# A change to a kernel

A Trainium2 kernel in raw Bass. Each change is traced through the code before it is run; then its result is given, and at the end why.

## The inputs

From the reference program:

~~~python
kernel_name = 'mk_adaln_d2_jaxref_r8_4f40ed'
~~~

The reference program's inputs, by name, type and shape:

~~~text
L0_attn_x: float32 [16, 512, 128]
L0_attn_w_attn: float32 [128, 384]
L0_attn_w_proj: float32 [128, 128]
L0_ffn_W_r: float32 [128, 128]
L0_ffn_W_k: float32 [128, 128]
L0_ffn_W_v: float32 [128, 128]
L0_ffn_mu_r: float32 [128]
L0_ffn_mu_k: float32 [128]
L0_c: float32 [16, 128]
L0_wmod: float32 [128, 768]
L1_attn_Wq: float32 [128, 128]
L1_attn_Wk: float32 [128, 128]
L1_attn_Wv: float32 [128, 128]
L1_attn_Wg: float32 [128, 128]
L1_attn_Wo: float32 [128, 128]
L1_attn_gn_w: float32 [128]
L1_attn_gn_b: float32 [128]
L1_ffn_Wqkv: float32 [384, 128]
L1_ffn_bqkv: float32 [384]
L1_ffn_Wo: float32 [128, 128]
L1_ffn_bo: float32 [128]
L1_ffn_g1: float32 [128]
L1_ffn_be1: float32 [128]
L1_ffn_g2: float32 [128]
L1_ffn_be2: float32 [128]
L1_ffn_Wg: float32 [8, 128]
L1_ffn_W1: float32 [8, 128, 512]
L1_ffn_b1: float32 [8, 512]
L1_ffn_W2: float32 [8, 512, 128]
L1_ffn_b2: float32 [8, 128]
L1_c: float32 [16, 128]
L1_wmod: float32 [128, 768]
~~~

## The kernel

This version passes the check below. Parts that the changes do not touch are left out, as marked.

~~~python
from contextlib import ExitStack
import concourse.bass as bass
from concourse import mybir
F32 = mybir.dt.float32
I32 = mybir.dt.int32
U32 = mybir.dt.uint32
ALU = mybir.AluOpType
ACT = mybir.ActivationFunctionType
AX = mybir.AxisListType
B, T, C = 16, 512, 128
P = 128
TPB = T // P
NT = B * TPB
H, D = 16, 8
# ... lines 15 to 18 left out
E, DF = 8, 512
FC = DF // P
SLOTS = 71
CAP = B * T + P
TO, RS, MR, XO, GO = P, P + 1, P + 2, P + 3, 2 * P + 3
ROW = 3 * P + 3
# ... lines 25 to 30 left out
def wait(e, sem, value):
    if isinstance(value, int) and value <= 0:
        return
    e.wait_ge(sem, value)
def clamp(v, link, out, x, tmp):
    link(v.scalar_tensor_tensor(out=tmp[0], in0=x, scalar=-1.0, in1=x, op0=ALU.mult, op1=ALU.max))
    link(v.tensor_scalar(tmp[1], x, 0.0, 2.0, ALU.is_ge, ALU.mult))
    link(v.tensor_scalar(tmp[0], tmp[0], GATE_MIN, None, ALU.max))
    link(v.scalar_tensor_tensor(out=out, in0=tmp[1], scalar=-1.0, in1=tmp[0], op0=ALU.add, op1=ALU.mult))
def linked(v, chain):
    count = [0]
    def link(ins):
        count[0] += 1
        ins.then_inc(chain, 1)
        v.wait_ge(chain, count[0])
    return link
def prologue(nc, A, K):
    with ExitStack() as ctx:
        sb = lambda n, s, d=F32: ctx.enter_context(nc.sbuf_tensor(n, s, d))
        sem = lambda n: ctx.enter_context(nc.semaphore(n))
# ... lines 51 to 61 left out
        chain, zset, stats = sem("chain0"), sem("zset"), sem("stats0")
# ... lines 63 to 157 left out
def attention(nc, A, K, layer):
# ... lines 159 to 164 left out
    with ExitStack() as ctx:
        sb = lambda n, s, d=F32: ctx.enter_context(nc.sbuf_tensor(f"a{layer}_{n}", s, d))
        sem = lambda n: ctx.enter_context(nc.semaphore(f"a{layer}_{n}"))
        pb = lambda n: ctx.enter_context(nc.psum_tensor(f"a{layer}_{n}", [P, 512], F32))
        pS = [pb(f"pS{c}") for c in range(3)]
        pR, pT, pQ, pI, pO = pb("pR"), pb("pT"), pb("pQ"), pb("pI"), pb("pO")
# ... lines 171 to 198 left out
        xn_ready, xn_T, hT_ready = sem("xn_ready"), sem("xn_T"), sem("hT_ready")
# ... lines 200 to 221 left out
        def pair(b, u, d):
            if isinstance(b, int) and not 0 <= 2 * b + u + d < NP:
                return None
            return b + (u + d) // 2, (u + d) % 2
# ... lines 226 to 229 left out
        def act_normalise(act, b, t):
            wait(act, xn_T, 4 * b - 3 + t)
            act.activation(xn[:, t, :], tile(K.X, 4 * b + t), ACT.Identity, bias=column(K.nmr, 4 * b + t),
                           scale=column(K.rstd, 4 * b + t)).then_inc(xn_ready, 1)
# ... lines 234 to 239 left out
        def act_modulate(act, b):
# ... lines 241 to 244 left out
            act.activation(hT[:, :], pT[:, :], ACT.Identity, bias=column(K.mod[:, sh, :], b),
                           scale=column(K.mod[:, scl, :], b)).then_inc(hT_ready, 1)
# ... lines 247 to 302 left out
        def pool_kv(pool, b, u):
# ... lines 304 to 308 left out
            rows = vv[:, t:t + 2, :, :].rearrange("p t h j -> p (t h) j")
# ... lines 310 to 372 left out
        def act_yT(act, b, u, k=0):
# ... lines 374 to 378 left out
            else:
                act.wait_ge(y_T, n + 1)
                wait(act, yT_ready, n)
                act.activation(yaff[:, :], pI[:, YT:YT + 2 * P], ACT.Identity, bias=K.cols[:, GN_B:GN_B + 1],
                               scale=K.cols[:, GN_W:GN_W + 1]).then_inc(aff_done, 1)
# ... lines 384 to 410 left out
        def vec_sum(v, b, t):
# ... lines 412 to 414 left out
            rows = D
            if t > 0:
                v.wait_ge(inter_ready, 3 * b + t)
                rows = D + 1
# ... lines 419 to 436 left out
        def vec_var(v, b, u):
            n = 2 * b + u
            v.wait_ge(sq_done, n + 1)
            wait(v, sd_done, n)
            v.tensor_reduce(vs[:, :], sq[:, :, :].rearrange("p t (h j) -> p (t h) j", h=H), AX.X, ALU.add)\
             .then_inc(var_done, 1)
# ... lines 443 to 488 left out
        def read_gates(e, l0, l1, done):
            rows = A["xs"][16 * l0:16 * l1, :].rearrange("(a r) f -> a (r f)", a=1).to_broadcast([P, 16 * P * (l1 - l0)])
# ... lines 491 to 496 left out
        def vec_stats(v, b, u, k):
            v.wait_ge(x_done, 2 * b + u + 1)
            tile_stats(v, K, K.X, 4 * b + 2 * u + k, bn_done)
# ... lines 500 to 507 left out
        def pe_step(pe, b, u, first=False):
# ... lines 509 to 566 left out
        def act_step(act, b, u, phase, ahead=True):
            ta, tb, more = 2 * u, 2 * u + 1, known(b, 1)
            cur, last, back = pair(b, u, 0), pair(b, u, -1), pair(b, u, -2)
# ... lines 570 to 623 left out
        def vec_step(v, b, u):
            ta, tb, more = 2 * u, 2 * u + 1, known(b, 1)
            cur, last, ready = pair(b, u, 0), pair(b, u, -1), pair(b, u, -2)
            out, done = pair(b, u, -3), pair(b, u, -4)
# ... lines 628 to 690 left out
        def pool_step(pool, b, u, phase):
            last, out, ahead = pair(b, u, -1), pair(b, u, -3), pair(b, u, 1)
# ... lines 693 to 888 left out
def token_shift_ffn(nc, A, K):
    with ExitStack() as ctx:
        sb = lambda n, s, d=F32: ctx.enter_context(nc.sbuf_tensor(f"f_{n}", s, d))
        sem = lambda n: ctx.enter_context(nc.semaphore(f"f_{n}"))
        pb = lambda n: [ctx.enter_context(nc.psum_tensor(f"f_{n}{i}", [P, 512], F32)) for i in range(2)]
# ... lines 894 to 898 left out
        xn_ready, xn_T, h_ready, col_zero = sem("xn_ready"), sem("xn_T"), sem("h_ready"), sem("col_zero")
# ... lines 900 to 906 left out
        prep_in, prep_set, rows_ps, rows_ready, prep_ps, prep_done = (
# ... lines 908 to 919 left out
        def act_h(act, b, p):
            act.wait_ge(xn_T, 4 * b + 4)
            wait(act, xr_ready, b - 1)
            act.activation(h[:, p, 1:T + 1], pT[p][:, :], ACT.Identity, bias=K.mod[:, SB0, ds(b, 1)],
                           scale=K.mod[:, CB0, ds(b, 1)]).then_inc(h_ready, 1)
# ... lines 925 to 984 left out
        def vec_stats(v, b):
            for t in range(TPB):
                tile_stats(v, K, K.X, 4 * b + t, bn_done)
# ... lines 988 to 991 left out
        def pe_rows(pe):
# ... lines 993 to 995 left out
            for e in range(E):
                at = 32 * (e % 4)
# ... lines 998 to 1046 left out
        def there(b):
            return not isinstance(b, int) or 0 <= b < B
# ... lines 1049 to 1066 left out
        def vec_step(v, s, p):
            if there(s + 1):
                vec_mix(v, s + 1, 1 - p)
            if there(s - 1):
                vec_gate(v, s - 1, 1 - p)
            if there(s - 2):
                vec_stats(v, s - 2)
            if there(s - 1):
                vec_residual(v, s - 1, 1 - p)
# ... lines 1076 to 1080 left out
        def run(e, step, between=None):
            step(e, 0, 0)
            if between:
                between(e)
            step(e, 1, 1)
            for i in range(1, B // 2 - 2):
                step(e, 2 * i, 0)
                step(e, 2 * i + 1, 1)
            for s in range(B - 4, B + 1):
                step(e, s, s % 2)
        with nc.Block() as block:
            @block.tensor
            def _(pe):
# ... lines 1094 to 1097 left out
                run(pe, pe_step, between=pe_router)
            @block.scalar
            def _(act):
# ... lines 1101 to 1106 left out
                run(act, act_step)
            @block.vector
            def _(v):
# ... lines 1110 to 1115 left out
                run(v, vec_step, between=vec_router)
                v.wait_ge(x_done, B)
                vec_stats(v, B - 1)
            @block.gpsimd
            def _(pool):
                pool.tensor_copy(bv_rep[:, :], K.cols[:, BV:BV + 1].to_broadcast([P, P])).then_inc(prep_set, 1)
                pool.tensor_copy(be1[:, :], K.cols[:, BE1:BE1 + 1].to_broadcast([P, P])).then_inc(prep_set, 1)
                pool.tensor_scalar(wg1[:, :], K.wg8[:, :], K.cols[:, G1:G1 + 1], None, ALU.mult).then_inc(prep_set, 1)
                b2 = K.w1[:, :, DF + FC:]
                pool.wait_ge(rstd_ready, 2)
                pool.tensor_tensor(b2, b2, K.rows[:, 1, :].unsqueeze(1).to_broadcast([P, E, P]), ALU.add).then_inc(b2_done, 1)
# ... lines 1127 to 1130 left out
                run(pool, pool_step)
            @block.sync
            def _(sp):
                sp.dma_start(bo_row[:, :], A["L1_ffn_bo"].rearrange("(a n) -> a n", a=1).to_broadcast([P, P])).then_inc(bo_in, 16)
# ... lines 1135 to 1137 left out
def attend_and_route(nc, A, K, slot_row, expert):
    G = NT // 4
    left = sorted(set(nc.released_uncleared_semaphores) - set(K.cleared))
    UG, RG, VG = 7, 6, 5
    with ExitStack() as ctx:
        sb = lambda n, s, d=F32: ctx.enter_context(nc.sbuf_tensor(f"m_{n}", s, d))
        sem = lambda n: ctx.enter_context(nc.semaphore(f"m_{n}"))
        pb = lambda n: ctx.enter_context(nc.psum_tensor(f"m_{n}", [P, 512], F32))
        pT, pq, pk, pS, pO = (pb(n) for n in ("pT", "pq", "pk", "pS", "pO"))
        rows_ps = ctx.enter_context(nc.psum_tensor("m_rows_ps", [P, 3 * 512], F32))
# ... lines 1148 to 1154 stand in the diff
        span = lambda r, n: slice(4 * (groups(r)[0] % n), 4 * (groups(r)[0] % n) + tiles(r))
        xn = sb("xn", [P, 4, P])
        U, S = sb("U", [P, 4 * UG, P]), sb("S", [P, 4 * RG, ROW])
# ... lines 1158 to 1163 left out
        pc, ax = sb("pc", [P, 2, 16, 32]), K.ax
        oT = sb("oT", [P, 4 * P])
        x_in = [sem(f"x_in{g}") for g in range(G)]
        stats, var_ready, std_ready, rstd_ready = sem("stats"), sem("var"), sem("std"), sem("rstd")
        xn_ready, h1_ready, h_ready = sem("xn_ready"), sem("h1_ready"), sem("h_ready")
        h_T, hT_ready, q_ps, k_ps, v_ps = sem("h_T"), sem("hT_ready"), sem("q_ps"), sem("k_ps"), sem("v_ps")
        q_ready, kc_ready, v_ready = sem("q_ready"), sem("kc_ready"), sem("v_ready")
        kx_in, ax_in = [sem(f"kx_in{i}") for i in range(2)], [sem(f"ax_in{i}") for i in range(2)]
        s_ps, mx_ready, sm_ready, ex_ready = sem("s_ps"), sem("mx_ready"), sem("sm_ready"), sem("ex_ready")
        sum_ready, rc_ready, pn_ready, pc_ready = sem("sum_ready"), sem("rc_ready"), sem("pn_ready"), sem("pc_ready")
        o_ps, oT_ready, w_ps, u_ready, bn_done = sem("o_ps"), sem("oT_ready"), sem("w_ps"), sem("u_ready"), sem("bn_done")
        gate_done, xb_ready, mask_ready, lg_ready = sem("gate_done"), sem("xb_ready"), sem("mask_ready"), sem("lg_ready")
        before, ones, steps = (sb(n, [P, P]) for n in ("before", "ones", "steps"))
        tie, caps, ids = sb("tie", [P, E]), sb("caps", [P, E]), sb("ids", [P, NT])
# ... lines 1178 to 1184 stand in the diff
        fill_i, fill_t, pad_at = (sb(n, [P, E], I32) for n in ("fill_i", "fill_t", "pad_at"))
# ... lines 1186 to 1198 stand in the diff
        flat = lambda t: t[:, :, :].rearrange("p a b -> p (a b)")
        over = lambda row: row.unsqueeze(1).to_broadcast([P, 4, P])
        by_e = lambda t, n: t.unsqueeze(2).to_broadcast([P, n, E])
        ring = lambda g: slice(4 * (g % RG), 4 * (g % RG) + 4)
        pair = lambda r: span(r, RG)
        half = lambda r: span(r, 4)
# ... lines 1205 to 1208 left out
        def act_stats(act, part, n):
            act.wait_ge(var_ready, 5 * part + 4)
            act.activation(K.std[:, n], K.var[:, n], ACT.Ln, bias=K.eps[:, 0:1], scale=1.0 / P).then_inc(ln_ready, 1)
            act.wait_ge(ln_ready, part + 1)
            act.activation(K.rstd[:, n], K.std[:, n], ACT.Exp, scale=-0.5).then_inc(std_ready, 1)
        def vec_x_var(v, part, n):
# ... lines 1215 to 1218 left out
            v.scalar_tensor_tensor(out=K.std[:, n], in0=K.diff[:, n], scalar=P / 4.0, in1=K.diff[:, n],
                                   op0=ALU.mult, op1=ALU.mult).then_inc(var_ready, 1)
# ... lines 1221 to 1223 left out
        def vec_x_offset(v, part, n):
            v.wait_ge(std_ready, part + 1)
            v.wait_ge(var_ready, 5 * part + 5)
            v.scalar_tensor_tensor(out=K.nmr[:, n], in0=K.diff[:, n], scalar=-0.5, in1=K.rstd[:, n],
                                   op0=ALU.mult, op1=ALU.mult).then_inc(rstd_ready, 1)
        def act_xn(act, g):
            wait(act, h1_ready, g)
            wait(act, rstd_ready, sum(1 for _, lo, hi in PARTS.values() if g >= lo))
            for t in range(4):
                act.activation(xn[:, t, :], K.X[:, ds(4 * g + t, 1), :].rearrange("p a f -> p (a f)"), ACT.Identity,
                               bias=K.nmr[:, ds(4 * g + t, 1)], scale=K.rstd[:, ds(4 * g + t, 1)]).then_inc(xn_ready, 1)
        def pool_scale(pool, g):
            pool.wait_ge(xn_ready, 4 * g + 4)
            wait(pool, h_T, g - UG + 1)
            wait(pool, u_ready, g - UG + 1)
            pool.tensor_tensor(U[:, held(g), :], xn[:, :, :], over(K.tab[:, 1, :]), ALU.mult).then_inc(h1_ready, 1)
# ... lines 1240 to 1250 stand in the diff
            for t in range(4):
                mm = pe.transpose(pT[:, t * P:(t + 1) * P], U[:, 4 * (g % UG) + t, :], K.ident[:, :])
            mm.then_inc(h_T, 1)
        def act_hT(act, g):
            act.wait_ge(h_T, g + 1)
            wait(act, v_ps, g)
            act.activation(hT[:, :], pT[:, :], ACT.Copy).then_inc(hT_ready, 1)
        def pe_qk(pe, g):
            pe.wait_ge(hT_ready, g + 1)
            wait(pe, q_ready, g)
            pe.matmul(pq[:, :], K.W[:, W_FQ, :], hT[:, :], start=True, stop=True).then_inc(q_ps, 1)
# ... lines 1262 to 1270 stand in the diff
            mm.then_inc(v_ps, 1)
        def act_q(act, g):
            act.wait_ge(q_ps, g + 1)
            wait(act, s_ps, g - 1)
# ... lines 1275 to 1280 left out
        def sp_kx(sp, g):
            sp.wait_ge(kc_ready, g + 1)
            wait(sp, s_ps, g - 1)
            for hd in range(FH):
                rows = slice(32 * hd, 32 * hd + 32)
                sp.dma_start(kx[rows, g % 2, hd, :], kc[rows, g % 2, :]).then_inc(kx_in[g % 2], 16)
        def act_v(act, g):
            act.wait_ge(v_ps, g + 1)
            wait(act, o_ps, g - VG + 1)
            wait(act, lg_ready, g - VG + 1)
            act.activation(v_[:, g % VG, :, :], pv, ACT.Copy).then_inc(v_ready, 1)
        def pe_scores(pe, g):
# ... lines 1293 to 1299 stand in the diff
            pe.wait_ge(kx_in[g % 2], 64 * (g // 2 + 1))
            for t in range(4):
                for c in range(4):
                    at = t * P + 32 * c
                    mm = pe.matmul(pS[32 * c:32 * c + 32, t * P:(t + 1) * P].rearrange("p (h s) -> p h s", h=FH),
                                   qT[:, g % 2, at:at + 32], kx[:, g % 2, :, at:at + 32], start=False, stop=True,
                                   skip_group_check=True)
            mm.then_inc(s_ps, 1)
        def vec_max(v, g):
            v.wait_ge(s_ps, g + 1)
            v.tensor_reduce(mx[:, :], pS[:, :].rearrange("p (a s) -> p a s", s=32), AX.X, ALU.max).then_inc(mx_ready, 1)
        def vec_shift(v, g):
            v.wait_ge(mx_ready, g + 1)
            wait(v, ex_ready, g)
            v.tensor_tensor(sm[:, :, :], pS[:, :].rearrange("p (a s) -> p a s", s=32),
                            mx[:, :].unsqueeze(2).to_broadcast([P, 16, 32]), ALU.subtract).then_inc(sm_ready, 1)
        def act_exp(act, g):
            act.wait_ge(sm_ready, g + 1)
            wait(act, pn_ready, g)
            act.activation(flat(ex), flat(sm), ACT.Exp, scale=float(FD) ** -0.5).then_inc(ex_ready, 1)
        def vec_total(v, g):
            v.wait_ge(ex_ready, g + 1)
            wait(v, rc_ready, g)
            v.tensor_reduce(sm_sum[:, :], ex[:, :, :], AX.X, ALU.add).then_inc(sum_ready, 1)
        def vec_reciprocal(v, g):
# ... lines 1325 to 1331 stand in the diff
            wait(v, pc_ready, g)
            v.tensor_tensor(pn[:, :, :], ex[:, :, :], rc.unsqueeze(2).to_broadcast([P, 16, 32]),
                            ALU.mult).then_inc(pn_ready, 1)
        def vec_transpose(v, g):
            v.wait_ge(pn_ready, g + 1)
# ... lines 1337 to 1353 stand in the diff
                    mm = pe.matmul(pO[32 * hd:32 * hd + 32, t * P:(t + 1) * P].rearrange("p (c s) -> p c s", c=4),
                                   v_[:, g % VG, t, 32 * hd:32 * hd + 32], ax[:, g % 2, :, at:at + 32],
                                   start=True, stop=True, skip_group_check=True)
            mm.then_inc(o_ps, 1)
        def act_o(act, g):
            act.wait_ge(o_ps, g + 1)
            wait(act, w_ps, g)
            act.activation(oT[:, :], pO[:, :], ACT.Identity, bias=K.cols[:, BVO:BVO + 1]).then_inc(oT_ready, 1)
        def pe_out(pe, g):
            pe.wait_ge(oT_ready, g + 1)
            pe.wait_ge(v_ready, min(g + 4, G))
# ... lines 1365 to 1368 left out
            mm.then_inc(w_ps, 1)
        def vec_u(v, g):
            v.wait_ge(w_ps, g + 1)
# ... lines 1372 to 1374 left out
            v.tensor_tensor(S[:, ring(g), 0:P], pU[:, :, 0:P], U[:, held(g), :], ALU.add).then_inc(u_ready, 1)
        def vec_logits(v, g):
            v.wait_ge(w_ps, g + 1)
            v.wait_ge(v_ready, g + 1)
# ... lines 1379 to 1394 stand in the diff
                act.wait_ge(tab_in, 5 * 16)
# ... lines 1396 to 1429 stand in the diff
            if r == 0:
                pe.wait_ge(tab_in, 5 * 16)
# ... lines 1432 to 1451 stand in the diff
        def pool_row(pool, g, t):
            if t == 0:
                pool.wait_ge(dest_ready, unit(g) + 1)
                pool.wait_ge(place_done, g + 1)
                pool.wait_ge(rstd_done, unit(g) + 1)
                pool.wait_ge(mr_done, unit(g) + 1)
                pool.wait_ge(u_ready, g + 1)
                pool.wait_ge(xb_in[g % RG], 16 * (g // RG + 1))
                pool.wait_ge(gate_in[g % RG], 16)
            at = 4 * (g % 2) + t
            pool.indirect_dma_start(out=A["ys"], out_offset=bass.IndirectOffsetOnAxis(ap=dest[:, g // 2 % 2, at:at + 1], axis=0),
                                    in_=S[:, 4 * (g % RG) + t, :], in_offset=None, bounds_check=E * CAP - 1, oob_is_err=False)\
                .then_inc(rows_out[g % RG], 16)
        def act_scale_w1(act, e):
            act.activation(K.w1[:, e, 0:DF], K.w1[:, e, 0:DF], ACT.Identity, scale=K.cols[:, G1:G1 + 1]).then_inc(scaled, 1)
        def there(g):
            return 0 <= g < G
# ... lines 1469 to 1474 stand in the diff
            if there(s - 1):
                pe_values(pe, s - 1)
            if there(s + 3):
# ... lines 1478 to 1486 stand in the diff
                act_xn(act, s + 4)
            if there(s + 2):
                act_q(act, s + 2)
                act_k(act, s + 2)
            if there(s):
# ... lines 1492 to 1509 stand in the diff
                act_scale_w1(act, s)
            if 0 <= s < RG:
                act.dma_start(S[:, ring(s), GO:], K.gw[:, :].unsqueeze(1).to_broadcast([P, 4, P])).then_inc(gate_in[s], 16)
# ... lines 1513 to 1583 stand in the diff
            for s in range(-4, G + 5):
                if s in before:
                    before[s]()
                step(e, s)
        with nc.Block() as block:
            @block.sync
            def _(sp):
                xs = A["xs"].rearrange("(g n p) f -> g p n f", p=P, n=4)
                for g in range(4, G):
                    sp.dma_start(K.X[:, 4 * g:4 * g + 4, :], xs[g]).then_inc(x_in[g], 16)
# ... lines 1594 to 1596 left out
                sp.dma_start(tie[:, :], A["k_tie"]).then_inc(tab_in, 16)
                sp.dma_start(ids[:, :], A["k_ids"]).then_inc(tab_in, 16)
                def sp_xb(sp, g):
                    sp.wait_ge(xb_ready, g + 1)
                    if g >= RG:
                        sp.wait_ge(rows_out[g % RG], 64 * (g // RG))
                    sp.dma_start(S[:, ring(g), XO:GO], K.X[:, 4 * g:4 * g + 4, :]).then_inc(xb_in[g % RG], 16)
                def sp_step(sp, s):
                    if there(s + 2):
                        sp_kx(sp, s + 2)
# ... lines 1607 to 1613 stand in the diff
                    write_pad(sp, e)
                sp.wait_ge(pads_out, 16 * (E + SLOTS - NT))
                sp.wait_ge(tab_in, 5 * 16)
            @block.tensor
            def _(pe):
                run(pe, pe_step)
                pe.wait_ge(pos_read, 9)
                pe.matmul(sums, ones[:, :], upto[:, :, 8], start=True, stop=True).then_inc(sum_ps, 1)
            @block.scalar
            def _(act):
                act.preload_act_table_set("natural_log_exp_and_others")
                run(act, act_step)
                act.wait_ge(pads_ready, 3)
                for e in range(1, E, 2):
                    write_pad(act, e)
# ... lines 1629 to 1638 stand in the diff
                    link(v.memset(reset[:, :, :], 1.0))
                    link(v.memset(reset[:, :, 0:1], 0.0))
                    link(v.tensor_copy(hot[:, :, 0], caps[:, :]))
                def after_step(k):
                    for g in range(3):
                        v.wait_ge(xb_in[g], 16)
# ... lines 1645 to 1651 stand in the diff
                v.tensor_copy(pad_at[:, :], filled).then_inc(pads_ready, 1)
                link(v.scalar_tensor_tensor(out=count_, in0=caps[:, :], scalar=-float(P), in1=filled,
                                            op0=ALU.mult, op1=ALU.add))
# ... lines 1655 to 1657 left out
                link(v.tensor_tensor_scan(ends, ones[:, 0:E], fill, 0.0, ALU.mult, ALU.add))
                link(v.tensor_scalar(spare, fill, -1.0, float(CAP), ALU.mult, ALU.add))
                link(v.tensor_tensor(beyond, ends.unsqueeze(1).to_broadcast([P, SLOTS, E]),
                                     steps[:, 0:SLOTS].unsqueeze(2).to_broadcast([P, SLOTS, E]), ALU.is_le))
                link(v.tensor_reduce(expf, beyond, AX.X, ALU.add))
                link(v.tensor_scalar(expf, expf, float(E - 1), None, ALU.min))
                link(v.tensor_copy(expert[:, :], expf))
                link(v.tensor_tensor(beyond, beyond, spare.unsqueeze(1).to_broadcast([P, SLOTS, E]),
                                     ALU.mult))
                link(v.tensor_reduce(jump, beyond, AX.X, ALU.add))
                link(v.tensor_tensor(slot_row[:, :], jump, steps[:, 0:SLOTS], ALU.add))
            @block.gpsimd
            def _(pool):
                pool.tensor_copy(mask[:, :], K.mask[:, :]).then_inc(mask_ready, 1)
                pool.memset(ones[:, :], 1.0).then_inc(ones_set, 1)
                run(pool, pool_step)
                clear_semaphores(pool, left)
                for i in range(RG):
                    pool.wait_ge(rows_out[i], 64 * ((G - 1 - i) // RG + 1))
def run_experts(nc, A, K, slot_row, expert, out):
    ROWS = 20
    with ExitStack() as ctx:
        sb = lambda n, s, d=F32: ctx.enter_context(nc.sbuf_tensor(f"x_{n}", s, d))
        sem = lambda n: ctx.enter_context(nc.semaphore(f"x_{n}"))
        pb = lambda n: ctx.enter_context(nc.psum_tensor(f"x_{n}", [P, 512], F32))
        pT, pA, pB, pZ = ([pb(f"{n}{i}") for i in range(2)] for n in ("pT", "pA", "pB", "pZ"))
        yl, yn, o = sb("yl", [P, ROWS, ROW]), sb("yn", [P, 6, P]), sb("o", [P, 4, P])
        place = sb("place", [P, SLOTS], U32)
# ... lines 1686 to 1693 left out
        yb_ready, u_ready, bn_ready, mv_ready, sd_ready, rs_ready, tm_ready, o_ready = (
            sem(n) for n in ("yb_ready", "u_ready", "bn_ready", "mv_ready", "sd_ready", "rs_ready", "tm_ready", "o_ready"))
        half = FC // 2 * P
# ... lines 1697 to 1701 left out
        def sp_rows(sp, j):
            at = sp.value_load(slot_row[0:1, j:j + 1], min_val=0, max_val=E * CAP + P * (SLOTS - NT - 1))
# ... lines 1704 to 1707 left out
            sp.dma_start(yl[:, j % ROWS, :], A["ys"][ds(at, P), :]).then_inc(y_in[j % ROWS], 16)
        def act_yn(act, j):
# ... lines 1710 to 1713 left out
            act.activation(yn[:, j % 6, :], yl[:, r, 0:P], ACT.Identity, bias=yl[:, r, MR:MR + 1],
                           scale=yl[:, r, RS:RS + 1]).then_inc(yn_ready, 1)
# ... lines 1716 to 1730 left out
        def vec_yg(v, j):
            v.wait_ge(yn_ready, j + 1)
            wait(v, u_ready, j - 3)
            v.tensor_tensor(yb[:, j % 4, :], yn[:, j % 6, :], K.rows[:, 0, :], ALU.mult).then_inc(yg_ready, 1)
# ... lines 1735 to 1754 left out
        def vec_h(v, j):
            v.wait_ge(h_ps, j + 1)
            wait(v, z_ps, j - 1)
            for c in range(2):
                a = v.tensor_scalar(hT[:, j % 2, half + c * P:half + (c + 1) * P], pB[j % 2][:, c * P:(c + 1) * P],
# ... lines 1760 to 1807 left out
        def pool_places(pool, r):
            n, at = min(4, SLOTS - 4 * r), 4 * r % ROWS
# ... lines 1810 to 1932 left out
        sb = lambda n, s, d=F32: ctx.enter_context(nc.sbuf_tensor(n, s, d))
        sem = lambda n: ctx.enter_context(nc.semaphore(n))
        K.X = sb("X", [P, NT, P])
# ... lines 1936 to 1941 left out
        K.bo, K.rows, K.mask = sb("bo", [P, P]), sb("rows", [P, 4, P]), sb("mask", [2, P + 32])
        K.kx, K.ax = sb("kx", [P, 2, FH, 4 * P]), sb("ax", [P, 2, 4, 4 * P])
        K.wv, K.wo, K.c8 = sb("wv", [P, PE_]), sb("wo", [P, PE_]), sb("c8", [P, E])
# ... lines 1945 to 1949 left out
        K.raw = lambda i: scratch[:, i * P:(i + 1) * P]
# ... lines 1951 to 1971 left out
def kernel(**inputs):
# ... lines 1973 to 1977 left out
    for name in _INS:
        a = np.ascontiguousarray(inputs[name])
        arrays[f"in_{name}_dram"] = a
        A[name] = nc.dram_tensor(f"in_{name}_dram", a.shape, mybir.dt.from_np(a.dtype), kind="ExternalInput").ap()
    for name, a in constants().items():
        arrays[f"in_{name}_dram"] = a
        A[name] = nc.dram_tensor(f"in_{name}_dram", a.shape, mybir.dt.from_np(a.dtype), kind="ExternalInput").ap()
    A["xs"] = nc.dram_tensor("xs", (B * T, C), F32, kind="Internal").ap()
    A["ys"] = nc.dram_tensor("ys", (E * CAP + (SLOTS - NT) * P, ROW), F32, kind="Internal").ap()
# ... lines 1987 to 1990 left out
~~~

## The check

Each version is built for the chip and then run in the instruction-level simulator with its race detector on. The run must end, and the outputs must be finite and agree with the reference within bounds. A version can fail by a data race, a semaphore race, a deadlock, NaN or inf, wrong values, a read of memory that it has not written, or a refusal by the build. The simulator fills memory that was never written with NaN and refuses most reads of bytes that still belong to an earlier tile.

## Change 1, to the kernel above

~~~diff
--- before.py
+++ after.py
@@ -1148,7 +1148,9 @@
         four = lambda at: rows_ps[:, at:at + 4 * PE_].rearrange("p (t f) -> p t f", f=PE_)
         pv, pU = four(512 - 3 * PE_), four(1024 - PE_)
         pos, sums = rows_ps[:, 0:8 * E].rearrange("p (e n) -> p e n", e=E), rows_ps[:, 8 * E:9 * E]
-        rc, lg, first = pS[:, 0:16], pS[:, 64:64 + 8 * E].rearrange("p (n e) -> p n e", e=E), pS[:, 128:136]
+        rc, lg, first = pS[:, 0:16], pO[:, 64:64 + 8 * E].rearrange("p (n e) -> p n e", e=E), pO[:, 128:136]
+        ramp, rs_ps = pO[:, 256:256 + 9 * E], pO[:, 136:144]
+        posf = rows_ps[:, 9 * E:9 * E + 8]
         unit = lambda g: g // 2 if g < G - 2 else g - G // 2 + 1
         groups = lambda r: [2 * r, 2 * r + 1] if r < G // 2 - 1 else [r + G // 2 - 1]
         tiles = lambda r: 4 * len(groups(r))
@@ -1178,7 +1180,7 @@
         c8, ubn = K.c8, sb("ubn", [P, 4, 6])
         uln, umv, pick, raw = sb("uln", [P, 8]), sb("umv", [P, 16, 2]), sb("pick", [P, 8, E]), sb("raw", [P, 16, E])
         gb = sb("gb", [P, P])
-        best, posf = sb("best", [P, 8]), sb("posf", [P, 8])
+        best = sb("best", [P, 8])
         hot, upto, reset = (sb(n, [P, E, 9]) for n in ("hot", "upto", "reset"))
         dest = sb("dest", [P, 2, 8], U32)
         filled, count_, fill, ends, spare = (K.X[:, 7, E * i:E * i + E] for i in range(5))
@@ -1186,13 +1188,14 @@
         beyond = K.X[:, 0:5, :].rearrange("p a f -> p (a f)")[:, 0:SLOTS * E].rearrange("p (j e) -> p j e", e=E)
         pad = K.X[:, 8:12, :].rearrange("p a f -> p (a f)")[:, 0:ROW]
         expf, jump = K.X[:, 5, 0:SLOTS], K.X[:, 6, 0:SLOTS]
-        scaled = sem("scaled")
+        scaled, ramp_done = sem("scaled"), sem("ramp_done")
         tab_in = sem("tab_in")
         ln_ready, uln_ready = sem("ln"), sem("uln")
         chain, hot_ready, pos_ps, pos_read, dest_ready = (sem("chain"), sem("hot_ready"), sem("pos_ps"), sem("pos_read"),
                                                           sem("dest_ready"))
         var_done, place_done, rstd_done, mr_done, sum_ps = (sem("var_done"), sem("place_done"), sem("rstd_done"),
                                                             sem("mr_done"), sem("sum_ps"))
+        rs_ready = sem("rs_ready")
         ones_set, pads_out, pads_ready = sem("ones_set"), sem("pads_out"), sem("pads_ready")
         gate_in = [sem(f"gate_in{i}") for i in range(RG)]
         xb_in, rows_out = [sem(f"xb_in{i}") for i in range(RG)], [sem(f"rows_out{i}") for i in range(RG)]
@@ -1240,11 +1243,11 @@
         def pool_h(pool, g):
             pool.wait_ge(h1_ready, g + 1)
             pool.tensor_tensor(U[:, held(g), :], U[:, held(g), :], over(K.tab[:, 0, :]), ALU.add).then_inc(h_ready, 1)
-        def pool_xb(pool, g):
-            pool.wait_ge(xn_ready, 4 * g + 4)
-            pool.wait_ge(gate_done, 1)
+        def vec_xb(v, g):
+            v.wait_ge(xn_ready, 4 * g + 4)
+            v.wait_ge(gate_done, 1)
             x = K.X[:, ds(4 * g, 4), :]
-            pool.tensor_tensor(x, x, over(gb[:, :]), ALU.add).then_inc(xb_ready, 1)
+            v.tensor_tensor(x, x, over(gb[:, :]), ALU.add).then_inc(xb_ready, 1)
         def pe_T(pe, g):
             pe.wait_ge(h_ready, g + 1)
             wait(pe, hT_ready, g)
@@ -1262,9 +1265,10 @@
             wait(pe, kc_ready, g)
             pe.matmul(pk[:, :], K.W[:, W_FK, :], hT[:, :], start=True, stop=True).then_inc(k_ps, 1)
         def pe_v(pe, g):
+            pe.wait_ge(hT_ready, g + 1)
             wait(pe, u_ready, g - 3)
             wait(pe, lg_ready, g - 3)
-            wait(pe, pos_read, (g - 5) // 2)
+            wait(pe, dest_ready, (g - 4) // 2)
             wait(pe, v_ready, g)
             for t in range(4):
                 mm = pe.matmul(pv[:, t, :], hT[:, t * P:(t + 1) * P], K.wv[:, :], start=True, stop=True)
@@ -1293,7 +1297,6 @@
             if g == 0:
                 pe.wait_ge(mask_ready, 1)
             wait(pe, pn_ready, g)
-            wait(pe, hot_ready, (g - 3) // 2)
             pe.matmul(pS[:, :], mask[:, 0:P], mask[:, P:].unsqueeze(1).to_broadcast([2, 16, 32]), start=True, stop=False,
                       skip_group_check=True)
             pe.wait_ge(q_ready, g + 1)
@@ -1325,7 +1328,6 @@
             v.wait_ge(sum_ready, g + 1)
             wait(v, pn_ready, g)
             v.wait_ge(sm_ready, g + 1)
-            wait(v, hot_ready, (g - 2) // 2)
             v.reciprocal(rc, sm_sum[:, :]).then_inc(rc_ready, 1)
         def vec_probs(v, g):
             v.wait_ge(rc_ready, g + 1)
@@ -1337,17 +1339,18 @@
             if g >= 2:
                 v.wait_ge(ax_in[g % 2], 64 * (g // 2))
             v.transpose(pc[:, g % 2, :, :], pn[:, :, :]).then_inc(pc_ready, 1)
-        def sp_ax(sp, g):
-            sp.wait_ge(pc_ready, g + 1)
-            wait(sp, o_ps, g - 1)
-            for c in range(4):
+        def ax_bands(q, g, bands):
+            q.wait_ge(pc_ready, g + 1)
+            wait(q, o_ps, g - 1)
+            for c in bands:
                 rows = slice(32 * c, 32 * c + 32)
-                sp.dma_start(ax[rows, g % 2, c, :], pc[rows, g % 2, :, :].rearrange("p a s -> p (a s)"))\
-                  .then_inc(ax_in[g % 2], 16)
+                q.dma_start(ax[rows, g % 2, c, :], pc[rows, g % 2, :, :].rearrange("p a s -> p (a s)"))\
+                 .then_inc(ax_in[g % 2], 16)
         def pe_values(pe, g):
             pe.wait_ge(ax_in[g % 2], 64 * (g // 2 + 1))
             pe.wait_ge(v_ready, g + 1)
             wait(pe, oT_ready, g)
+            wait(pe, hot_ready, (g - 1) // 2)
             for t in range(4):
                 for hd in range(FH):
                     at = t * P + 32 * hd
@@ -1379,16 +1382,16 @@
             wait(v, hot_ready, g // 2 - 1)
             v.tensor_tensor(raw[:, 4 * (g % 4):4 * (g % 4) + 4, :], pU[:, :, P:], v_[:, g % VG, :, P:], ALU.add)\
              .then_inc(lg_ready, 1)
-        def vec_stats(v, g):
+        def vec_stats(v, g, ts=range(4)):
             v.wait_ge(u_ready, g + 1)
             wait(v, var_done, 4 * g)
-            for t in range(4):
+            for t in ts:
                 v.bn_stats(ubn[:, t, :], S[:, 4 * (g % RG) + t, 0:P]).then_inc(bn_done, 1)
-        def vec_var(v, g):
+        def vec_var(v, g, ts=range(4)):
             v.wait_ge(bn_done, 4 * g + 4)
             wait(v, uln_ready, g // 2 - 1)
             wait(v, mr_done, g // 2 - 1)
-            for t in range(4):
+            for t in ts:
                 v.bn_aggr(umv[:, 4 * (g % 4) + t, :], ubn[:, t, :]).then_inc(var_done, 1)
         def act_places(act, g):
             if g == 0:
@@ -1396,34 +1399,73 @@
             if g >= RG:
                 act.wait_ge(rows_out[g % RG], 64 * (g // RG))
             act.activation(S[:, ring(g), TO], ids[:, 4 * g:4 * g + 4], ACT.Copy).then_inc(place_done, 1)
+        def values_out(r):
+            return min(groups(r)[-1] + 2, G)
         def act_rstd(act, r):
             n = tiles(r)
             act.wait_ge(var_done, 4 * groups(r)[-1] + 4)
             wait(act, rstd_done, r)
             act.activation(uln[:, 0:n], umv[:, half(r), 1], ACT.Ln, bias=K.eps[:, 0:1]).then_inc(uln_ready, 1)
             act.wait_ge(uln_ready, r + 1)
+            act.wait_ge(oT_ready, values_out(r))
+            act.activation(rs_ps[:, 0:n], uln[:, 0:n], ACT.Exp, scale=-0.5).then_inc(rs_ready, 1)
             act.activation(S[:, pair(r), RS], uln[:, 0:n], ACT.Exp, scale=-0.5).then_inc(rstd_done, 1)
-        def vec_choose(v, link, r):
+        def vec_choose_logits(v, done, last, r):
             n = tiles(r)
-            ties = tie[:, :].unsqueeze(1).to_broadcast([P, n, E])
-            lgn, mine = lg[:, 0:n, :], hot[:, :, 1:1 + n].rearrange("p e n -> p n e")
             v.wait_ge(lg_ready, groups(r)[-1] + 1)
-            v.wait_ge(rstd_done, r + 1)
+            v.wait_ge(rs_ready, r + 1)
+            done(v.tensor_tensor(lg[:, 0:n, :], raw[:, half(r), :], by_e(rs_ps[:, 0:n], n), ALU.mult))
+        def vec_choose_carry(v, r):
+            v.wait_ge(oT_ready, values_out(r))
+            v.tensor_copy(ramp, reset[:, :, :].rearrange("p e n -> p (e n)")).then_inc(ramp_done, 1)
+        def vec_choose_mean(v, r):
+            v.wait_ge(rs_ready, r + 1)
+            v.scalar_tensor_tensor(out=S[:, pair(r), MR], in0=umv[:, half(r), 0], scalar=-1.0, in1=rs_ps[:, 0:tiles(r)],
+                                   op0=ALU.mult, op1=ALU.mult).then_inc(mr_done, 1)
+        def vec_choose_offset(v, done, last, r):
+            n = tiles(r)
+            last()
+            done(v.tensor_tensor(lg[:, 0:n, :], lg[:, 0:n, :], c8[:, :].unsqueeze(1).to_broadcast([P, n, E]), ALU.add))
+        def vec_choose_best(v, done, last, r):
+            n = tiles(r)
+            last()
+            done(v.tensor_reduce(best[:, 0:n], lg[:, 0:n, :], AX.X, ALU.max))
+        def vec_choose_equal(v, done, last, r):
+            n = tiles(r)
+            last()
+            done(v.tensor_tensor(lg[:, 0:n, :], lg[:, 0:n, :], by_e(best[:, 0:n], n), ALU.is_ge))
+        def vec_choose_ties(v, done, last, r):
+            n = tiles(r)
+            last()
+            done(v.tensor_tensor(lg[:, 0:n, :], lg[:, 0:n, :], tie[:, :].unsqueeze(1).to_broadcast([P, n, E]), ALU.mult))
+        def vec_choose_first(v, done, last, r):
+            n = tiles(r)
+            last()
+            done(v.tensor_reduce(first[:, 0:n], lg[:, 0:n, :], AX.X, ALU.max))
+        def vec_choose_hot(v, done, last, r):
+            n = tiles(r)
+            last()
             wait(v, pos_ps, r)
-            v.wait_ge(sm_ready, min(2 * r + 5, G))
             if r == G // 2 - 1:
-                link(v.memset(hot[:, :, 5:9], 0.0))
-            v.scalar_tensor_tensor(out=S[:, pair(r), MR], in0=umv[:, half(r), 0], scalar=-1.0, in1=S[:, pair(r), RS],
-                                   op0=ALU.mult, op1=ALU.mult).then_inc(mr_done, 1)
-            link(v.tensor_tensor(lgn, raw[:, half(r), :], by_e(S[:, pair(r), RS], n), ALU.mult))
-            link(v.tensor_tensor(lgn, lgn, c8[:, :].unsqueeze(1).to_broadcast([P, n, E]), ALU.add))
-            link(v.tensor_reduce(best[:, 0:n], lgn, AX.X, ALU.max))
-            link(v.tensor_tensor(lgn, lgn, by_e(best[:, 0:n], n), ALU.is_ge))
-            link(v.tensor_tensor(lgn, lgn, ties, ALU.mult))
-            link(v.tensor_reduce(first[:, 0:n], lgn, AX.X, ALU.max))
-            link(v.tensor_tensor(mine, ties, by_e(first[:, 0:n], n), ALU.is_equal))
-            v.tensor_tensor_scan(upto[:, :, :].rearrange("p e n -> p (e n)"), reset[:, :, :].rearrange("p e n -> p (e n)"),
+                done(v.memset(hot[:, :, 5:9], 0.0))
+            done(v.tensor_tensor(hot[:, :, 1:1 + n].rearrange("p e n -> p n e"), tie[:, :].unsqueeze(1).to_broadcast([P, n, E]),
+                                 by_e(first[:, 0:n], n), ALU.is_equal))
+        def vec_choose_scan(v, last, r):
+            last()
+            v.wait_ge(ramp_done, r + 1)
+            v.tensor_tensor_scan(upto[:, :, :].rearrange("p e n -> p (e n)"), ramp,
                                  hot[:, :, :].rearrange("p e n -> p (e n)"), 0.0, ALU.mult, ALU.add).then_inc(hot_ready, 1)
+        def vec_choose(v, done, last, r):
+            vec_choose_logits(v, done, last, r)
+            vec_choose_mean(v, r)
+            vec_choose_offset(v, done, last, r)
+            vec_choose_carry(v, r)
+            vec_choose_best(v, done, last, r)
+            vec_choose_equal(v, done, last, r)
+            vec_choose_ties(v, done, last, r)
+            vec_choose_first(v, done, last, r)
+            vec_choose_hot(v, done, last, r)
+            vec_choose_scan(v, last, r)
         def pe_rank(pe, r):
             pe.wait_ge(hot_ready, r + 1)
             wait(pe, pos_read, r)
@@ -1432,20 +1474,32 @@
                 pe.wait_ge(ones_set, 1)
             pe.matmul(pos, before[:, :], hot[:, :, 1:9], start=True, stop=False)
             pe.matmul(pos, ones[:, :], upto[:, :, 0:8], start=False, stop=True).then_inc(pos_ps, 1)
-        def vec_dest(v, link, r):
-            n, at = tiles(r), 4 * (groups(r)[0] % 2)
+        def vec_dest_pick(v, r):
+            n = tiles(r)
             v.wait_ge(pos_ps, r + 1)
             wait(v, hot_ready, r + 1)
             v.tensor_tensor(pick[:, 0:n, :], pos[:, :, 0:n].rearrange("p e n -> p n e"),
                             hot[:, :, 1:1 + n].rearrange("p e n -> p n e"), ALU.mult).then_inc(pos_read, 1)
+        def vec_dest_sum(v, done, r):
+            n = tiles(r)
             v.wait_ge(pos_read, r + 1)
-            link(v.tensor_reduce(posf[:, 0:n], pick[:, 0:n, :], AX.X, ALU.add))
+            done(v.tensor_reduce(posf[:, 0:n], pick[:, 0:n, :], AX.X, ALU.add))
+        def vec_dest_cast(v, last, r):
+            n, at = tiles(r), 4 * (groups(r)[0] % 2)
+            last()
             for g in groups(r):
                 if g >= 4:
                     v.wait_ge(rows_out[(g - 4) % RG], 64 * ((g - 4) // RG + 1))
             v.tensor_copy(dest[:, groups(r)[0] // 2 % 2, at:at + n], posf[:, 0:n]).then_inc(dest_ready, 1)
+        def vec_dest_carry(v, done, r):
+            v.wait_ge(pos_read, r + 1)
             if r < G // 2:
-                link(v.tensor_copy(hot[:, :, 0], upto[:, :, 8]))
+                done(v.tensor_copy(hot[:, :, 0], upto[:, :, 8]))
+        def vec_dest(v, done, last, r):
+            vec_dest_pick(v, r)
+            vec_dest_sum(v, done, r)
+            vec_dest_cast(v, last, r)
+            vec_dest_carry(v, done, r)
         def write_pad(q, e):
             at = q.value_load(pad_at[0:1, e:e + 1], min_val=0, max_val=E * CAP - P)
             q.dma_start(A["ys"][ds(at, P), :], pad).then_inc(pads_out, 16)
@@ -1469,6 +1523,8 @@
         def pe_step(pe, s):
             if there(s):
                 pe_scores(pe, s)
+            if even(s - 4) and s <= G:
+                pe_rank(pe, (s - 4) // 2)
             if there(s + 2):
                 pe_qk(pe, s + 2)
                 pe_v(pe, s + 2)
@@ -1478,9 +1534,7 @@
                 pe_T(pe, s + 3)
             if there(s - 1):
                 pe_out(pe, s - 1)
-            if even(s - 4) and s < G:
-                pe_rank(pe, (s - 4) // 2)
-            if G - 1 <= s <= G + 1:
+            if s == G or s == G + 1:
                 pe_rank(pe, s - 9)
         def act_step(act, s):
             if there(s + 4):
@@ -1492,18 +1546,18 @@
                 act_exp(act, s)
             if there(s + 2):
                 act_v(act, s + 2)
-            if s == G - 1 or s == G:
-                act_rstd(act, s - 9)
             if there(s - 1):
                 act_o(act, s - 1)
             if there(s + 3):
                 act_hT(act, s + 3)
             if s in PARTS:
                 act_stats(act, *part_of(s))
+            if even(s - 3) and s < G:
+                act_rstd(act, (s - 3) // 2)
+            if s == G:
+                act_rstd(act, s - 9)
             if there(s - 2):
                 act_places(act, s - 2)
-            if even(s - 3) and s < G - 1:
-                act_rstd(act, (s - 3) // 2)
             if s == G + 1:
                 act_rstd(act, s - 9)
             if 0 <= s < E:
@@ -1513,71 +1567,83 @@
             if 0 <= s - RG < SLOTS - NT:
                 at = E * CAP + P * (s - RG)
                 act.dma_start(A["ys"][at:at + P, :], A["k_pad"]).then_inc(pads_out, 16)
+            if there(s):
+                ax_bands(act, s, (2, 3))
         def x_stats(v, s):
             for g in x_groups.get(s, []):
                 if g >= 4:
                     v.wait_ge(x_in[g], 16)
                 for n in range(4 * g, 4 * g + 4):
                     tile_stats(v, K, K.X, n, stats)
-        def vec_step(v, s, link):
+        def vec_step(v, s, done, last):
+            choice = (s - 3) // 2 if even(s - 3) and s < G else None
+            place = (s - 4) // 2 if even(s - 4) and s <= G else None
             if there(s - 2):
                 vec_u(v, s - 2)
                 vec_logits(v, s - 2)
-                vec_stats(v, s - 2)
-            if even(s - 5) and s < G:
-                vec_dest(v, link, (s - 5) // 2)
+            if place is not None:
+                vec_dest_pick(v, place)
+            if there(s - 2):
+                vec_stats(v, s - 2, (0,))
+            if place is not None:
+                vec_dest_sum(v, done, place)
+            if there(s - 2):
+                vec_stats(v, s - 2, (1,))
+                vec_stats(v, s - 2, (2,))
+            if place is not None:
+                vec_dest_cast(v, last, place)
+                vec_dest_carry(v, done, place)
+            if there(s - 2):
+                vec_stats(v, s - 2, (3,))
             if there(s):
                 vec_max(v, s)
+            if there(s - 2):
+                vec_var(v, s - 2, (0, 1))
+            if there(s):
                 vec_shift(v, s)
             if there(s - 2):
-                vec_var(v, s - 2)
+                vec_var(v, s - 2, (2, 3))
             x_stats(v, s)
             if s in PARTS:
                 v.wait_ge(stats, 4 * (PARTS[s][2] - 2))
                 vec_x_var(v, *part_of(s))
-            if even(s - 4) and s < G:
-                vec_choose(v, link, (s - 4) // 2)
             if there(s):
                 vec_total(v, s)
                 vec_reciprocal(v, s)
                 vec_probs(v, s)
                 vec_transpose(v, s)
+            if there(s + 3):
+                vec_xb(v, s + 3)
+            if choice is not None:
+                vec_choose_logits(v, done, last, choice)
+                vec_choose_mean(v, choice)
+                vec_choose_offset(v, done, last, choice)
+                vec_choose_carry(v, choice)
+                vec_choose_best(v, done, last, choice)
+                vec_choose_equal(v, done, last, choice)
+                vec_choose_ties(v, done, last, choice)
+                vec_choose_first(v, done, last, choice)
+                vec_choose_hot(v, done, last, choice)
+                vec_choose_scan(v, last, choice)
             if s in PARTS:
                 vec_x_offset(v, *part_of(s))
+            if s == G + 1:
+                vec_dest(v, done, last, s - 10)
             if s == G or s == G + 1:
-                vec_dest(v, link, s - 10)
-            if G - 1 <= s <= G + 1:
-                vec_choose(v, link, s - 9)
+                vec_choose(v, done, last, s - 9)
             if s == G + 1:
-                vec_dest(v, link, s - 9)
+                vec_dest(v, done, last, s - 9)
         def pool_step(pool, s):
-            if s >= G - 4:
-                if there(s - 5):
-                    pool_row(pool, s - 5, 0)
-                pool.wait_ge(s_ps, min(s + 1, G))
-                if there(s + 3):
-                    pool_xb(pool, s + 3)
-                if there(s - 5):
-                    pool_row(pool, s - 5, 1)
-                    pool.wait_ge(o_ps, min(s, G))
-                    pool_row(pool, s - 5, 2)
-                    pool.wait_ge(w_ps, min(s, G - 1))
-                    pool_row(pool, s - 5, 3)
-                return
-            if there(s - 5):
-                pool_row(pool, s - 5, 0)
+            if there(s - 4):
+                pool_row(pool, s - 4, 0)
+                pool_row(pool, s - 4, 1)
             if there(s + 4):
                 pool_scale(pool, s + 4)
-            if there(s - 5):
-                pool_row(pool, s - 5, 1)
+            if there(s - 4):
+                pool_row(pool, s - 4, 2)
+                pool_row(pool, s - 4, 3)
             if there(s + 4):
                 pool_h(pool, s + 4)
-            if there(s - 5):
-                pool_row(pool, s - 5, 2)
-            if there(s + 3):
-                pool_xb(pool, s + 3)
-            if there(s - 5):
-                pool_row(pool, s - 5, 3)
         def even(g):
             return there(g) and g % 2 == 0
         def run(e, step, before={}):
@@ -1607,7 +1673,7 @@
                     if there(s - 2):
                         sp_xb(sp, s - 2)
                     if there(s):
-                        sp_ax(sp, s)
+                        ax_bands(sp, s, (0, 1))
                 run(sp, sp_step)
                 sp.wait_ge(pads_ready, 3)
                 for e in range(0, E, 2):
@@ -1629,10 +1695,14 @@
             @block.vector
             def _(v):
                 count = [0]
-                def link(ins):
+                def done(ins):
                     count[0] += 1
                     ins.then_inc(chain, 1)
-                    v.wait_ge(chain, count[0])
+                def last():
+                    wait(v, chain, count[0])
+                def link(ins):
+                    done(ins)
+                    last()
                 v.tensor_tensor(gb[:, :], K.rows[:, 3, :], K.tab[:, 2, :], ALU.mult).then_inc(gate_done, 1)
                 def set_tables():
                     v.wait_ge(tab_in, 5 * 16)
@@ -1645,7 +1715,7 @@
                     v.memset(pad, 0.0).then_inc(pads_ready, 1)
                     v.wait_ge(pads_ready, 1)
                     v.memset(pad[:, TO:TO + 1], float(B * T)).then_inc(pads_ready, 1)
-                run(v, lambda v, s: vec_step(v, s, link),
+                run(v, lambda v, s: vec_step(v, s, done, last),
                     before={0: set_tables, 12: lambda: after_step(12)})
                 v.wait_ge(sum_ps, 1)
                 link(v.tensor_copy(filled, sums))
~~~

### Trace

1. The diff, hunk by hunk.
- Views: `lg`, `first` leave bank `pS` for `pO` (columns 64-127, 128-135). New in `pO`: `rs_ps` 136-143, `ramp` 256-327. `posf` moves from SBUF to `rows_ps` columns 72-79.
- Semaphores `ramp_done`, `rs_ready` are added.
- `pool_xb` becomes `vec_xb`.
- `pe_v` adds `hT_ready` and swaps its `pos_read` wait for `dest_ready, (g - 4) // 2`.
- `pe_scores` and `vec_reciprocal` lose `hot_ready`; `pe_values` gains `hot_ready, (g - 1) // 2`.
- `sp_ax` becomes `ax_bands`, two bands on SP and two on ACT.
- `vec_stats`, `vec_var` are split by `ts`; `act_rstd` also writes `rs_ps`.
- `vec_choose`, `vec_dest` are cut into pieces using `done`/`last` on `chain`.
- `pe_rank`, `act_rstd`, choose, dest and `pool_row` change steps.

2. Geometry. B=16 and TPB=4 give NT=64, G=16. Units 0-6 hold groups 2r, 2r+1; unit 7 is group 14, unit 8 is group 15. PE_ is taken as P+E=136, as `pU[:, :, P:]` being added into width-E `raw` shows. `pv` starts at 104 and ends at 648; `pU` starts at 888. Bank 0 of `rows_ps` thus holds `pos` 0-63, `sums` 64-71, `posf` 72-79 and the first three `pv` tiles. No columns overlap.

3. Can values overwrite the choice in `pO`? For r=0, `act_rstd` waits `oT_ready` 3, so `act_o(2)` is done. `pe_values(3)` waits `hot_ready` (3-1)//2=1, posted by the scan, the last reader of `ramp`. For r=6, `values_out` is 15, and `pe_values(15)` waits `hot_ready` 7. The interval is closed at both ends, and all Vector accesses to `pO` follow `rs_ready`, so ACT and Vector do not meet there either.

4. Do units 7 and 8, with no values between them, collide on `rs_ps`? `act_rstd(8)` waits `var_done` 64. That comes from `vec_var(15)` in step 17, queued behind all of `vec_choose(7)` from step 16. ScalarE and VectorE queues are strict FIFO by the Trainium skill's "PSUM — Partial Sum Buffer". `vec_choose(8)` then waits `rs_ready` 9. The order holds.

5. Operands. `logits` reads SBUF `raw` and PSUM `rs_ps`; `offset`, `equal`, `ties` and `hot` each take one PSUM tensor; the scan takes PSUM `ramp` and SBUF `hot`; `mean` takes SBUF `umv` and PSUM `rs_ps`. PSUM writes are F32. `ramp` is written in all 72 columns before the scan and `ramp_done, r + 1` is waited. Nothing here is illegal or unwritten.

6. Does `done` without `last` leave a read-after-write open? `offset` through `scan` each open with `last()`, waiting for the full count. `vec_dest_carry` posts `chain` for `hot` column 0, and a later `last()` precedes the scan. `vec_dest_cast` waits after `vec_dest_sum`. Closed.

7. `ax_bands`: four DMAs of 16 still make 64 per group and parity. The DMAs of g wait `o_ps` g-1, so `pe_values(g-2)` has already taken its full count. Two queues sharing the semaphore cannot fill an early wait. ACT's wait for `pc_ready` in step s is met by `vec_transpose(s)`, which precedes the choice; no cycle.

8. Does the schedule deadlock? Step 4: `pe_rank(0)` needs the scan of vector step 3, which needs `rs_ready` from ACT step 3, `oT_ready` 3 and `pe_values(2)`, PE step 3. `pe_v(6)` in PE step 4 needs `dest_ready` 1: `vec_dest_pick(0)` needs `pos_ps` 1 from `pe_rank(0)`, which now stands ahead of `pe_v`. At s=16, `pe_rank(6)` precedes `pe_rank(7)`, and vector `place` 6 precedes `vec_choose(7)`. `vec_xb(s+3)` needs `act_xn` from ACT step s-1. `pool_row(s-4)` needs the cast of vector step s or earlier. No cycle appears.

9. For units 0 to 5 `act_rstd` now precedes `act_places`, whose `rows_out` wait guarded the S ring. `act_rstd` waits `var_done`, downstream of `vec_u`, which writes the same ring slot. The `rows_out` wait in `vec_u` would be in lines 1372 to 1374, which are left out. The old tail also placed `act_rstd(6)` ahead of `act_places(13)`. No fault is shown.

10. Can `pe_rank` meet ACT reading `pv` in bank 0? At PE step s, `pe_out(s-2)` of the step before waited `v_ready` min(s+2, 16), so `act_v(s+1)` is finished. Closed.

11. Can PE meet Vector on `posf`, now in bank 0? Middle trip s=8: `pe_rank(2)` posts `pos_ps` 3; Vector picks, reduces into `posf`, and casts. `pe_v(10)` waits `dest_ready` (10-4)//2=3, so it starts after the cast. `pe_rank(7)` waits `hot_ready` 8, behind the cast of unit 6; `pe_rank(8)` waits `hot_ready` 9, behind `vec_dest(7)`. These close.

12. The last trip has one more PE write to bank 0, after `run(pe, pe_step)`: `pe.wait_ge(pos_read, 9)` and then `pe.matmul(sums, ones[:, :], upto[:, :, 8], ...)`. The ninth `pos_read` is posted by `vec_dest_pick(8)`. Next on Vector come `vec_dest_sum(8)`, which waits `pos_read` 9 and writes `posf` by `tensor_reduce`, and the cast that reads it. Does anything hold the matmul until the cast? PE steps 18 to 20 do nothing, and no `dest_ready` wait stands there. Vector waits `sum_ps` only after its `run`. So the same increment releases a TensorE write of columns 64-71 and a VectorE write of columns 72-79, in the same bank and all quadrants. While `posf` lay in SBUF, `pos_read` 9 was Vector's last access to this bank; that is no longer so. The Trainium skill's "PSUM — Partial Sum Buffer" states that disjoint columns of one bank and quadrant still collide between two engines, and that nothing arbitrates.

13. Weighing. Space shrinks, and the `pO` choreography, `chain` and the ordinary rank steps are ordered. The unclosed place is the final `sums` matmul against `posf` of unit 8 in bank 0; both are released by `pos_read` 9. The outputs could still come out finite, so the failure expected first is the report of unordered accesses to one PSUM bank.

Verdict before the run: it fails with a data race (chance of passing: 30 in 100).

### Result

The version failed with a data race.

~~~text
PsumBankConflict: PSUM bank conflict (core 0): PE WRITE(m_rows_ps) and the earlier DVE WRITE(m_rows_ps) both use PSUM bank 5, partitions 0-31, and nothing orders them: the earlier instruction is DVE instruction #1938 and engine PE is only synchronized with DVE instructions through #1937.
Prior Instruction I-15114 : DVE TensorReduce wait:S[m_pos_read]>=9 out=[dt.float32@m_rows_ps_set+72:[[1536, 128], [1, 4]]] in=[dt.float32@m_pick_set:[[64, 128], [8, 4], [1, 8]]] op=AluOpType.add axis=AxisListType.X  update:S[m_chain]++1
Current Instruction I-13283 :  PE Matmult wait:S[m_pos_read]>=9 out=[dt.float32@m_rows_ps_set+64:[[1536, 128], [1, 8]]] in=[dt.float32@m_upto_set+8:[[72, 128], [9, 8]], dt.float32@m_ones_set:[[128, 128], [1, 128]]] start_tensor_calc=True stop_tensor_calc=True tile_size=(128, 128) tile_position=(0, 0)  update:S[m_sum_ps]++1
~~~

## Trying a fix

Step 12 found it. PE's I-13283 writes m_rows_ps+64 on m_pos_read>=9; DVE's I-15114, instruction #1938, writes m_rows_ps+72 on the same count, in PSUM bank 5. PE is synchronized only through #1937. The matmul must wait for the unit 8 cast, dest_ready 9.

~~~diff
--- before.py
+++ after.py
@@ -1684,5 +1684,5 @@
             def _(pe):
                 run(pe, pe_step)
-                pe.wait_ge(pos_read, 9)
+                pe.wait_ge(dest_ready, 9)
                 pe.matmul(sums, ones[:, :], upto[:, :, 8], start=True, stop=True).then_inc(sum_ps, 1)
             @block.scalar
~~~

Units 0 to 8 each post dest_ready once, so 9 is the cast of unit 8. It follows the reduce through chain and the pick through pos_read, so all Vector accesses to the bank precede the matmul. Vector reaches that cast without needing sum_ps; its rows_out waits concern earlier groups, so no cycle arises. The earlier pe_v and pe_rank writes are already ordered. The remaining risk is a second fault in the large reordering that this report hid. Chance of passing: 83 in 100.

The patched version passed the check.

The run confirms that waiting for unit 8's cast orders the last `sums` matmul; the patched version was not run on a chip. This cures the fault and gives up only that matmul's overlap with the last reduce and cast. The forecast's "all Vector accesses to the bank precede the matmul" is false: `link(v.tensor_copy(filled, sums))` reads the bank afterwards, held by `v.wait_ge(sum_ps, 1)`. The code shows no other place to mend.

## Why change 1 failed

The deciding rule is in the Trainium skill's "PSUM — Partial Sum Buffer": two engines that access one bank and quadrant at the same time collide even at disjoint columns, and nothing arbitrates. Before the change `posf` was an SBUF tile, so the ninth `pos_read` marked Vector's last use of the bank ahead of the matmul. A chip that overlaps the two writes raises `PSUM_COLLISION` and the Vector write is mostly dropped, which would spoil positions in `dest`. Whether they overlap on a chip: not run.

The trace in hindsight. Step 12 decided the case and reached the reported pair. Two details there are false. One is "a VectorE write of columns 72-79": unit 8 is group 15 alone, so n is 4 and the write covers 72-75. The other is that `pos_read` 9 "was Vector's last access to this bank": it was the last ahead of the matmul, and the copy of `sums` into `filled` comes after. Among the other deciding numbers, `values_out(6)` = 15, `var_done` 64 and (10-4)//2 = 3 hold. Step 9 rested on left-out lines of `vec_u`, and step 2 inferred PE_ as 136. Step 1 is wrong that `act_rstd` changes steps: every unit keeps its step (units 0 to 6 at s = 2r + 3, units 7 and 8 at s = 16 and 17), and at most its place within the step moves. Step 6 is wrong that every piece from `offset` through `scan` opens with `last()`: `vec_choose_carry` waits for `oT_ready` instead. It posts `ramp_done`, for which the scan waits, so nothing is left open there. The first run stopped at this conflict. The patched version passed the whole check, which bears out step 8's finding of no deadlock, and no second fault appeared.

To carry over. When a scratch tile moves into a PSUM bank that another engine also uses, recheck every access of that engine to the same bank and quadrants, reads and those after the main loop included: each must be ordered against the new accesses to the tile. A wait on the access that used to be the last no longer covers them.
